# A change to a kernel

A Trainium2 kernel in raw Bass for eight cores. Each change is traced through the code before it is run; then its result is given, and at the end why.

## The inputs

From the reference program:

~~~python
kernel_name = 'mk_seq_postln_d1_jaxref_1024_d87385'
def setup_inputs(seed: int = 0):
    np.random.seed(seed)
    _w = jnp.asarray
    def _L0_attn_setup():
        import jax, jax.numpy as jnp
        import numpy as np
        SEQ_LEN = 2048
        DIM_EMB = 1024
        DIM_K = 1024
        DIM_V = 1024
        BATCH = 4
        key = jax.random.key(seed)
        kx, kq, kk, kv, ko = jax.random.split(key, 5)
        s = DIM_EMB ** (-0.5)
        return {'x': jax.random.normal(kx, (BATCH, SEQ_LEN, DIM_EMB), dtype=jnp.float32), 'Wq': jax.random.normal(kq, (DIM_EMB, DIM_K), dtype=jnp.float32) * s, 'Wk': jax.random.normal(kk, (DIM_EMB, DIM_K), dtype=jnp.float32) * s, 'Wv': jax.random.normal(kv, (DIM_EMB, DIM_V), dtype=jnp.float32) * s, 'Wo': jax.random.normal(ko, (DIM_V, DIM_V), dtype=jnp.float32) * DIM_V ** (-0.5)}
    _L0_attn_in = _L0_attn_setup()
    def _L0_ffn_setup():
        import jax, jax.numpy as jnp
        import numpy as np
        DIM = 1024
        HIDDEN = 3072
        SCALE = 1.0 / 127.0
        def _dequant(w_int, dtype):
            return w_int.astype(dtype) * jnp.asarray(SCALE, dtype)
        key = jax.random.key(seed)
        k_x, k_g, k_u, k_d = jax.random.split(key, 4)
        x = jax.random.normal(k_x, (4, 2048, DIM), dtype=jnp.float32)
        w_gate = jax.random.randint(k_g, (HIDDEN, DIM), -127, 128, dtype=jnp.int32)
        w_up = jax.random.randint(k_u, (HIDDEN, DIM), -127, 128, dtype=jnp.int32)
        w_down = jax.random.randint(k_d, (DIM, HIDDEN), -127, 128, dtype=jnp.int32)
        return {'x': x, 'w_gate': w_gate, 'w_up': w_up, 'w_down': w_down}
    _L0_ffn_in = _L0_ffn_setup()
    _d = {
        "L0_attn_x": _L0_attn_in["x"],
        "L0_attn_Wq": _L0_attn_in["Wq"],
        "L0_attn_Wk": _L0_attn_in["Wk"],
        "L0_attn_Wv": _L0_attn_in["Wv"],
        "L0_attn_Wo": _L0_attn_in["Wo"],
        "L0_ffn_w_gate": _L0_ffn_in["w_gate"],
        "L0_ffn_w_up": _L0_ffn_in["w_up"],
        "L0_ffn_w_down": _L0_ffn_in["w_down"],
    }
    _x0 = _d["L0_attn_x"]
    _d["L0_attn_x"] = jax.random.normal(jax.random.fold_in(jax.random.key(seed), 1), (16, 2048, 1024), dtype=_x0.dtype)
    del _x0
    return _d
~~~

## The kernel

This version passes the check below.

~~~python
import numpy as np
import concourse.bass as bass
import concourse.mybir as mybir
from concourse.bass_utils import run_bass_kernel_spmd
F32 = mybir.dt.float32
BF16 = mybir.dt.bfloat16
I32 = mybir.dt.int32
AF = mybir.ActivationFunctionType
ALU = mybir.AluOpType
AX = mybir.AxisListType
P = 128
S = 2048
D = 1024
H = 3072
NT = S // P
ND = D // P
NH = H // P
NG = NT // 4
SEQ_PER_CORE = 2
N_CORES = 8
NU = SEQ_PER_CORE * NT
NB = SEQ_PER_CORE * NG
INV_SQRT_DK = 1.0 / 32.0
DEQ = 1.0 / 127.0
EPS = 1e-5
KB = 1024
NXR = 3
NXT = 6
NV = 18
NE = 3
LAG = 2
NTP = 4
NHP = NH // 2
NBLK = NU // 2
ITS = ([(hp, tp) for tp0 in (0, 2) for hp in (0, 1) for tp in (tp0, tp0 + 1)]
       + [(hp, tp) for hp in range(2, NHP) for tp in range(NTP)])
NIT = len(ITS)
G_MM = 14
G_DVE = 12
G_ACT = 6
D_MM = 7
D_DVE = 8
LEAD = 10
def q_index(G, m):
    return m if G == 0 else step_index(4 * (G - 1) + m // 2) + m % 2
def step_index(u):
    return 8 + 4 * min(u, NU - 4) + 2 * max(u - (NU - 4), 0)
def v_index(u, h):
    return step_index(u) + (2 if u < NU - 4 else 0) + h
def build_program():
    nc = bass.Bass("TRN2", target_bir_lowering=False)
    x_d = nc.dram_tensor("x", [SEQ_PER_CORE, S, D], F32, kind="ExternalInput")
    xt_d = nc.dram_tensor("xt", [SEQ_PER_CORE, NG, P, ND, 512], F32, kind="ExternalInput")
    wqt_d = nc.dram_tensor("wqt", [2, 4, P, 2, 512], F32, kind="ExternalInput")
    wkt_d = nc.dram_tensor("wkt", [2, 4, P, 2, 512], F32, kind="ExternalInput")
    wvt_d = nc.dram_tensor("wvt", [2, 4, P, 2, 512], F32, kind="ExternalInput")
    wo_d = nc.dram_tensor("wo", [2, 4, P, 2, 512], F32, kind="ExternalInput")
    wgu_d = nc.dram_tensor("wgu", [NH, P, 2, ND, P], I32, kind="ExternalInput")
    wdt_d = nc.dram_tensor("wdt", [12, P, 4, 512], I32, kind="ExternalInput")
    out_d = nc.dram_tensor("out", [SEQ_PER_CORE, S, D], F32, kind="ExternalOutput")
    y_dram = nc.dram_tensor("ydram", [SEQ_PER_CORE * S, D], F32, kind="Internal")
    ybf_dram = nc.dram_tensor("ybf", [SEQ_PER_CORE * S, D], BF16, kind="Internal")
    wdx_dram = nc.dram_tensor("wdx", [12, P, 7, 512], BF16, kind="Internal")
    h_dram = nc.dram_tensor("hdram", [NBLK, P, NH, 256], BF16, kind="Internal")
    PS = nc.alloc_psum_tensor("PS", [P, 4096], F32)
    avail = nc.sbuf_bytes_remaining - 1024
    backing = nc.alloc_sbuf_tensor("backing", [P, avail], mybir.dt.uint8)
    base = nc.lookup_mloc(backing).addr
    def at(name, off, shape, dtype):
        return nc.alloc_sbuf_tensor_at(name, list(shape), dtype, offset=base + off)
    def bank(k, width=512):
        return PS[:, k * 512:k * 512 + width]
    identb = at("identb", 0, [P, P], BF16)
    maskb = at("maskb", 256, [P, P], BF16)
    nmax = at("nmax", 512, [P, 4], F32)
    rs = at("rs", 544, [P, 4], F32)
    ri = at("ri", 576, [P, 4], F32)
    mhalf = at("mhalf", 608, [P, 1], F32)
    stats = at("stats", 640, [P, 2, 2, 6], F32)
    mv = at("mv", 736, [P, 2, 2], F32)
    ve = at("ve", 768, [P, 2], F32)
    rstd = at("rstd", 800, [P, 2], F32)
    shift = at("shift", 832, [P, 2], F32)
    xr = [at(f"xr{i}", 2 * KB + 4 * KB * i, [P, D], F32) for i in range(NXR)]
    R = 14 * KB
    A = at("A", R, [P, ND, D], BF16)
    B = at("B", R + 16 * KB, [P, ND, D], BF16)
    wq = [at(f"wq{i}", R + 32 * KB + 8 * KB * i, [P, ND, 512], BF16) for i in range(2)]
    wk = [at(f"wk{i}", R + 130 * KB + 8 * KB * i, [P, ND, 512], BF16) for i in range(2)]
    wv = [at(f"wv{i}", R + 96 * KB + 8 * KB * i, [P, ND, 512], BF16) for i in range(2)]
    wo = [at(f"wo{i}", R + 112 * KB + 8 * KB * i, [P, ND, 512], BF16) for i in range(2)]
    xT = [at(f"xT{i}", R + 48 * KB + 8 * KB * i, [P, ND, 512], BF16) for i in range(NXT)]
    qT = [at(f"qT{i}", R + 32 * KB + 8 * KB * i, [P, ND, 512], BF16) for i in range(2)]
    V = [at(f"v{i}", R + (96 + 2 * i) * KB, [P, D], BF16) for i in range(NV)]
    E = [at(f"E{i}", o * KB, [P, S], BF16) for i, o in enumerate((146, 150, 154))]
    ET = [at(f"ET{i}", o * KB, [P, NT, P], BF16) for i, o in enumerate((158, 162, 166))]
    WA = [at(f"wa{i}", (14 + 14 * i) * KB, [P, 2, ND, P], BF16) for i in range(2)]
    WB = [at(f"wb{i}", (18 + 14 * i) * KB, [P, 2, ND, P], BF16) for i in range(2)]
    WS = [[at(f"ws{i}{j}", (22 + 14 * i + 2 * j) * KB, [P, 2, 4, P], BF16) for j in range(3)] for i in range(2)]
    ra = [at(f"ra{i}", o * KB, [P, ND, 512], BF16) for i, o in enumerate((170, 78, 198, 94))]
    rb = [at(f"rb{i}", o * KB, [P, ND, 512], BF16) for i, o in enumerate((178, 86, 102, 122))]
    ys = [[at(f"ys{i}{j}", o * KB, [P, 4, 512], BF16) for j, o in enumerate(of)]
          for i, of in enumerate(((186, 190, 194), (46, 50, 138), (110, 114, 118), (130, 134, 142)))]
    tmp = [at(f"tmp{i}", o * KB, [P, 512], F32) for i, o in enumerate([42, 44, 158, 160, *range(54, 70, 2)])]
    Tg, Cg, Tu, Cu, s12, s21 = [tmp[2 * i:2 * i + 2] for i in range(6)]
    wst = at("wst", 70 * KB, [P, 7, 512], BF16)
    hst = [at(f"hst{i}", o * KB, [P, 4, 2, 256], BF16) for i, o in enumerate((146, 154, 166))]
    def wd_comp(name, of):
        return [at(f"{name}{i}", o * KB, [P, 4, 512], BF16) for i, o in enumerate(of)]
    wd12 = wd_comp("wd12", (14, 18, 22))
    wd21 = wd_comp("wd21", (150, 162, 170))
    wds0 = wd_comp("wds0", (174, 178, 182))
    wd22 = wd_comp("wd22", (186, 190, 194))
    wd11 = wd_comp("wd11", (46, 50, 78))
    wds21 = wd_comp("wds21", (82, 86, 90))
    wds12 = wd_comp("wds12", (138, 102, 106))
    wd_all = (wd12, wd21, wds0, wd22, wd11, wds21, wds12)
    wd_place = (1, 2, 6, 3, 0, 5, 4)
    hb = [at(f"hb{i}", o * KB, [P, NH, 256], BF16) for i, o in enumerate((110, 122, 54))]
    hs = [[at(f"hs{i}{j}", o * KB, [P, 12, P], BF16) for j, o in enumerate(of)]
          for i, of in enumerate(((198, 201, 10), (134, 142, 146), (66, 69, 72)))]
    dT = [at(f"dT{i}", (42 + 2 * i) * KB, [P, 512], F32) for i in range(2)]
    xd = [at(f"xd{i}", o * KB, [P, D], F32) for i, o in enumerate((2, 6, 28, 32))]
    def sem(name):
        return nc.alloc_semaphore(name=name)
    wq_in = [[sem(f"wq_in{a}{i}") for i in range(4)] for a in range(2)]
    wk_in = [[sem(f"wk_in{a}{i}") for i in range(4)] for a in range(2)]
    wv_in = [[sem(f"wv_in{a}{i}") for i in range(4)] for a in range(2)]
    wo_in = [[sem(f"wo_in{a}{i}") for i in range(4)] for a in range(2)]
    xt_in = [sem(f"xt_in{i}") for i in range(NXT)]
    w_in = [sem(f"w_in{i}") for i in range(2)]
    wd_in = [sem(f"wd_in{i}") for i in range(7)]
    wst_in = sem("wst_in")
    wst_out = sem("wst_out")
    xr_in = [sem(f"xr_in{i}") for i in range(NXR)]
    yt_in = [sem(f"yt_in{i}") for i in range(NTP)]
    xd_in = [sem(f"xd_in{i}") for i in range(4)]
    hb_in = [sem(f"hb_in{i}") for i in range(3)]
    h_out = [sem(f"h_out{i}") for i in range(3)]
    et_in = [sem(f"et_in{i}") for i in range(NE)]
    y_out = [sem(f"y_out{i}") for i in range(NXR)]
    yb_out = [sem(f"yb_out{i}") for i in range(NXR)]
    o_out = [sem(f"o_out{i}") for i in range(4)]
    pe_wp = sem("pe_wp")
    pe_proj = sem("pe_proj")
    pe_sc = sem("pe_sc")
    pe_att = sem("pe_att")
    pe_gu = sem("pe_gu")
    pe_dn = sem("pe_dn")
    act_wp = sem("act_wp")
    act_proj = sem("act_proj")
    act_exp = sem("act_exp")
    act_g = sem("act_g")
    act_d = sem("act_d")
    act_nrm = sem("act_nrm")
    dve_wp = sem("dve_wp")
    dve_nmax = sem("dve_nmax")
    dve_ri = sem("dve_ri")
    dve_res = sem("dve_res")
    dve_d = sem("dve_d")
    dve_st = sem("dve_st")
    dve_mv = sem("dve_mv")
    dve_nrm = sem("dve_nrm")
    dve_g = sem("dve_g")
    dve_yc = sem("dve_yc")
    dve_hs = sem("dve_hs")
    pool_const = sem("pool_const")
    pool_w = sem("pool_w")
    pool_yc = sem("pool_yc")
    pool_ws = sem("pool_ws")
    pool_shift = sem("pool_shift")
    pool_ve = sem("pool_ve")
    pool_rstd = sem("pool_rstd")
    def y_stores(u):
        return 16 * (u // NXR + 1)
    def h_stores(it, sl):
        return 16 * ((it - sl) // 3 + 1)
    def pe_program(e):
        for p in range(2):
            lw, rw = (wq, wk) if p == 0 else (wv, wo)
            l_in, r_in = (wq_in, wk_in) if p == 0 else (wv_in, wo_in)
            for quad in range(4):
                a, b = divmod(quad, 2)
                first = (4 * p + quad) % 2 * 4
                for kc in range(ND):
                    if quad < 3 and kc % 2 == 0:
                        e.wait_ge(l_in[a][kc // 2], 16)
                        e.wait_ge(r_in[b][kc // 2], 16)
                    for i in range(4):
                        if kc == 0 and 4 * p + quad >= 2:
                            done = 2 * (4 * p + quad - 2) + i // 2 + 1
                            e.wait_ge(dve_wp if i % 2 else act_wp, done)
                        mm = e.matmul(bank(first + i), lw[a][:, kc, i * P:(i + 1) * P], rw[b][:, kc, :],
                                      start=kc == 0, stop=kc == ND - 1)
                        if kc == ND - 1:
                            mm.then_inc(pe_wp, 1)
        def project_q(G, m):
            n = q_index(G, m)
            if m == 0:
                e.wait_ge(xt_in[G % NXT], 16 * (G // NXT + 1))
            if n == 0:
                e.wait_ge(act_wp, 16)
                e.wait_ge(dve_wp, 16)
            if n >= 2:
                e.wait_ge(act_proj, n - 1)
            for dc in range(ND):
                mm = e.matmul(bank(4 + (n + 1) % 2), A[:, dc, m * P:(m + 1) * P], xT[G % NXT][:, dc, :],
                              start=dc == 0, stop=dc == ND - 1)
            mm.then_inc(pe_proj, 1)
        def project_v(u):
            c = (u % 4) * P
            for h in range(2):
                n = v_index(u, h)
                e.wait_ge(act_proj, n - 1)
                for dc in range(ND):
                    mm = e.matmul(bank(4 + (n + 1) % 2), xT[(u // 4) % NXT][:, dc, c:c + P],
                                  B[:, dc, h * 512:(h + 1) * 512], start=dc == 0, stop=dc == ND - 1)
                mm.then_inc(pe_proj, 1)
        def scores(u):
            s, t = divmod(u, NT)
            g, j = divmod(t, 4)
            q = qT[(u // 4) % 2]
            e.wait_ge(act_proj, q_index(u // 4, ND - 1) + 1)
            if u == 0:
                e.wait_ge(pool_const, 2)
            else:
                e.wait_ge(act_exp, u)
            for c in range(g + 1):
                w = 512 if c < g else (j + 1) * P
                for dc in range(ND):
                    mm = e.matmul(bank(c, w), q[:, dc, j * P:(j + 1) * P], xT[(4 * s + c) % NXT][:, dc, 0:w],
                                  start=dc == 0, stop=dc == ND - 1)
                    if c == g and dc == 0:
                        e.matmul(PS[:, c * 512 + j * P:c * 512 + (j + 1) * P], identb[:], maskb[:],
                                 start=False, stop=False)
            mm.then_inc(pe_sc, 1)
        def attend(u):
            s, t = divmod(u, NT)
            e.wait_ge(et_in[u % NE], 16 * (u // NE + 1))
            e.wait_ge(act_proj, v_index(u, 1) + 1)
            if u > 0:
                e.wait_ge(dve_res, u)
            for h in range(2):
                for k in range(t + 1):
                    mm = e.matmul(bank(6 + h), ET[u % NE][:, k, :], V[(s * NT + k) % NV][:, h * 512:(h + 1) * 512],
                                  start=k == 0, stop=k == t)
            mm.then_inc(pe_att, 1)
        for m in range(ND):
            project_q(0, m)
        for u in range(NU):
            if u // 4 + 1 < NB:
                project_q(u // 4 + 1, 2 * (u % 4))
                project_q(u // 4 + 1, 2 * (u % 4) + 1)
            project_v(u)
            scores(u)
            if u >= LAG:
                attend(u - LAG)
        for u in range(NU - LAG, NU):
            attend(u)
        def gate_up(it):
            hp, tp = ITS[it]
            b = hp % 2
            bk = [bank((6 * it + j) % 8) for j in range(6)]
            gp, gq, up, uq, gr, ur = bk
            M = it * G_DVE
            def product(out, w, y, start):
                for dc in range(4):
                    mm = e.matmul(out, w[:, dc, :], y[:, dc, :], start=start and dc == 0, stop=dc == 3,
                                  skip_group_check=not start)
                mm.then_inc(pe_gu, 1)
            def w_ready(n):
                if tp == 0:
                    e.wait_ge(pool_w, 5 * hp + n)
            if tp == 0:
                e.wait_ge(w_in[b], 32 * (hp // 2 + 1))
            if hp == 0:
                if tp < 2:
                    e.wait_ge(dve_yc, tp + 1)
                else:
                    e.wait_ge(pool_yc, tp - 1)
            if it == 0:
                e.wait_ge(act_exp, NU)
                e.wait_ge(act_proj, v_index(NU - 1, 1) + 1)
            if it == 1:
                e.wait_ge(dve_res, NU)
            if it >= 2:
                e.wait_ge(dve_g, M - 2 * G_DVE + 10)
            product(gp, WA[b][:, 0, 0:4], rb[tp][:, 0:4], True)
            if it >= 2:
                e.wait_ge(dve_g, M - 2 * G_DVE + 12)
            product(gq, WB[b][:, 0, 4:8], ra[tp][:, 4:8], True)
            if it >= 1:
                e.wait_ge(dve_g, M - G_DVE + 7)
            product(up, WA[b][:, 1, 0:4], rb[tp][:, 0:4], True)
            if it >= 1:
                e.wait_ge(dve_g, M - G_DVE + 8)
            product(uq, WB[b][:, 1, 4:8], ra[tp][:, 4:8], True)
            if it >= 1:
                e.wait_ge(dve_g, M - G_DVE + 9)
            w_ready(1)
            product(gr, WS[b][0][:, 0], ys[tp][0], True)
            if it >= 1:
                e.wait_ge(dve_g, M - G_DVE + 11)
            product(ur, WS[b][0][:, 1], ys[tp][0], True)
            e.wait_ge(act_g, it * G_ACT + 1)
            w_ready(2)
            product(gp, WS[b][2][:, 0], rb[tp][:, 4:8], False)
            e.wait_ge(dve_g, M + 1)
            w_ready(3)
            product(gq, WS[b][1][:, 0], ra[tp][:, 0:4], False)
            e.wait_ge(act_g, it * G_ACT + 2)
            product(up, WS[b][2][:, 1], rb[tp][:, 4:8], False)
            e.wait_ge(dve_g, M + 2)
            product(uq, WS[b][1][:, 1], ra[tp][:, 0:4], False)
            e.wait_ge(act_g, it * G_ACT + 3)
            w_ready(4)
            product(gp, WA[b][:, 0, 4:8], ys[tp][2], False)
            e.wait_ge(act_g, it * G_ACT + 4)
            w_ready(5)
            product(gq, WB[b][:, 0, 0:4], ys[tp][1], False)
            e.wait_ge(dve_g, M + 5)
            product(up, WA[b][:, 1, 4:8], ys[tp][2], False)
            e.wait_ge(dve_g, M + 6)
            product(uq, WB[b][:, 1, 0:4], ys[tp][1], False)
        def down(blk):
            p, q, r = [bank(3 * (blk % 2) + j) for j in range(3)]
            h, (h0, h1, h2) = hb[blk % 3], hs[blk % 3]
            M = blk * D_DVE
            def product(out, a, w, start):
                for hc in range(12):
                    if blk == 0 and hc % 4 == 0:
                        e.wait_ge(wd_in[wd_all.index(w)], 16 * (hc // 4 + 1))
                    mm = e.matmul(out, a[:, hc, :], w[hc // 4][:, hc % 4, :],
                                  start=start and hc == 0, stop=hc == 11,
                                  skip_group_check=not start)
                mm.then_inc(pe_dn, 1)
            e.wait_ge(hb_in[blk % 3], 16 * (blk // 3 + 1))
            if blk == 0:
                e.wait_ge(dve_g, (NIT - 2) * G_DVE + 10)
            elif blk == 1:
                e.wait_ge(dve_g, (NIT - 1) * G_DVE + 11)
            else:
                e.wait_ge(dve_d, M - 2 * D_DVE + 7)
            product(p, h[:, 0:12, 0:P], wd12, True)
            if blk == 0:
                e.wait_ge(dve_g, (NIT - 2) * G_DVE + 12)
            elif blk >= 2:
                e.wait_ge(dve_d, M - 2 * D_DVE + 8)
            product(q, h[:, 12:24, P:256], wd21, True)
            if blk == 0:
                e.wait_ge(dve_g, (NIT - 1) * G_DVE + 7)
            e.wait_ge(dve_hs, 5 * blk + 1)
            product(r, h0, wds0, True)
            e.wait_ge(act_d, blk + 1)
            e.wait_ge(dve_hs, 5 * blk + 2)
            product(p, h1, wd22, False)
            e.wait_ge(dve_d, M + 1)
            e.wait_ge(dve_hs, 5 * blk + 3)
            product(q, h2, wd11, False)
            e.wait_ge(dve_d, M + 5)
            e.wait_ge(dve_hs, 5 * blk + 4)
            product(p, h[:, 12:24, 0:P], wds21, False)
            e.wait_ge(dve_d, M + 6)
            e.wait_ge(dve_hs, 5 * blk + 5)
            product(q, h[:, 0:12, P:256], wds12, False)
        for it in range(NIT):
            gate_up(it)
        for blk in range(NBLK):
            down(blk)
    def act_program(e):
        for p in range(2):
            dst = A if p == 0 else B
            for quad in range(4):
                a, b = divmod(quad, 2)
                for i in (0, 2):
                    k = 4 * (4 * p + quad) + i
                    e.wait_ge(pe_wp, k + 1)
                    e.activation(dst[:, a * 4 + i, b * 512:(b + 1) * 512], bank(k % 8), AF.Copy,
                                 scale=INV_SQRT_DK if p == 0 else 1.0).then_inc(act_wp, 1)
        def evict(n, dst):
            e.wait_ge(pe_proj, n + 1)
            e.copy(dst, bank(4 + (n + 1) % 2)).then_inc(act_proj, 1)
        for m in range(ND):
            evict(q_index(0, m), qT[0][:, m, :])
        for u in range(NU):
            G = u // 4 + 1
            if G < NB:
                for m in (2 * (u % 4), 2 * (u % 4) + 1):
                    evict(q_index(G, m), qT[G % 2][:, m, :])
            for h in range(2):
                evict(v_index(u, h), V[u % NV][:, h * 512:(h + 1) * 512])
            es = u % NE
            w = (u % NT + 1) * P
            e.wait_ge(dve_nmax, u + 1)
            if u >= NE:
                e.wait_ge(et_in[es], 16 * (u // NE))
            e.activation(E[es][:, 0:w], PS[:, 0:w], AF.Exp, bias=nmax[:, u % 4:u % 4 + 1], scale=1.0,
                         accum_out=rs[:, u % 4:u % 4 + 1]).then_inc(act_exp, 1)
        for it in range(NIT):
            k = it % 2
            gp, gq, up, uq, gr, ur = [bank((6 * it + j) % 8) for j in range(6)]
            M = it * G_MM
            e.wait_ge(pe_gu, M + 1)
            e.copy(Tg[k][:], gp).then_inc(act_g, 1)
            e.wait_ge(pe_gu, M + 3)
            if it >= 2:
                e.wait_ge(dve_g, (it - 1) * G_DVE)
            e.copy(Tu[k][:], up).then_inc(act_g, 1)
            e.wait_ge(pe_gu, M + 7)
            e.activation(s12[k][:], gp, AF.Silu, scale=DEQ).then_inc(act_g, 1)
            e.wait_ge(pe_gu, M + 8)
            e.activation(s21[k][:], gq, AF.Silu, scale=DEQ).then_inc(act_g, 1)
            e.wait_ge(dve_g, it * G_DVE + 7)
            e.activation(gr, Cg[k][:], AF.Silu, scale=DEQ).then_inc(act_g, 1)
            e.wait_ge(dve_g, it * G_DVE + 8)
            e.activation(ur, Tg[k][:], AF.Silu, scale=DEQ).then_inc(act_g, 1)
        for blk in range(NBLK):
            e.wait_ge(pe_dn, blk * D_MM + 1)
            if blk >= 2:
                e.wait_ge(dve_d, (blk - 2) * D_DVE + 4)
            e.copy(dT[blk % 2][:], bank(3 * (blk % 2))).then_inc(act_d, 1)
            for v in (2 * blk, 2 * blk + 1):
                r = xd[v % 4]
                e.wait_ge(pool_shift, v + 1)
                e.activation(r[:], r[:], AF.Identity, bias=shift[:, v % 2:v % 2 + 1],
                             scale=rstd[:, v % 2:v % 2 + 1]).then_inc(act_nrm, 1)
    def dve_program(e):
        for p in range(2):
            dst = A if p == 0 else B
            for quad in range(4):
                a, b = divmod(quad, 2)
                for i in (1, 3):
                    k = 4 * (4 * p + quad) + i
                    e.wait_ge(pe_wp, k + 1)
                    e.tensor_scalar_mul(dst[:, a * 4 + i, b * 512:(b + 1) * 512], bank(k % 8),
                                        INV_SQRT_DK if p == 0 else 1.0).then_inc(dve_wp, 1)
        def row_stats(r, sl, h):
            return e.bn_stats(stats[:, sl, h, :], r[:, h * 512:(h + 1) * 512])
        def normalise(r, L):
            sl = L % 2
            e.wait_ge(dve_st, L + 1)
            if L >= 2:
                e.wait_ge(pool_ve, L - 1)
            e.bn_aggr(mv[:, sl, :], stats[:, sl, :, :].rearrange("p a c -> p (a c)")).then_inc(dve_mv, 1)
            e.wait_ge(pool_rstd, L + 1)
            e.tensor_scalar(r[:], r[:], mv[:, sl, 0:1], rstd[:, sl:sl + 1],
                            ALU.subtract, ALU.mult).then_inc(dve_nrm, 1)
        def attended(u):
            r = xr[u % NXR]
            q4 = u % 4
            e.wait_ge(act_exp, u + 1)
            e.reciprocal(ri[:, q4:q4 + 1], rs[:, q4:q4 + 1]).then_inc(dve_ri, 1)
            e.wait_ge(pe_att, u + 1)
            e.wait_ge(dve_ri, u + 1)
            e.wait_ge(xr_in[u % NXR], 16 * (u // NXR + 1))
            e.scalar_tensor_tensor(r[:], PS[:, 3072:4096], ri[:, q4:q4 + 1], r[:],
                                   ALU.mult, ALU.add).then_inc(dve_res, 1)
            e.wait_ge(dve_res, u + 1)
            row_stats(r, u % 2, 0)
            row_stats(r, u % 2, 1).then_inc(dve_st, 1)
            normalise(r, u)
        def y_sum(tp, op):
            a, b, (t0, t1, t2) = ra[tp], rb[tp], ys[tp]
            if op == 0:
                e.wait_ge(yt_in[tp], 128)
                e.tensor_tensor(t2[:], a[:, 4:8, :], b[:, 4:8, :], ALU.add)
            elif op == 1:
                e.tensor_tensor(t0[:], a[:, 0:4, :], b[:, 4:8, :], ALU.add)
            elif op == 2:
                e.tensor_tensor(t1[:], a[:, 0:4, :], b[:, 0:4, :], ALU.add)
            elif op == 3:
                e.tensor_tensor(a[:, 4:8, :], a[:, 4:8, :], a[:, 0:4, :], ALU.subtract)
            else:
                e.tensor_tensor(b[:, 0:4, :], b[:, 0:4, :], b[:, 4:8, :], ALU.subtract).then_inc(dve_yc, 1)
        for u in range(NU):
            e.wait_ge(pe_sc, u + 1)
            if u >= 4:
                e.wait_ge(act_exp, u - 3)
            e.reduce_max(nmax[:, u % 4:u % 4 + 1], PS[:, 0:(u % NT + 1) * P], axis=AX.X,
                         negate=True).then_inc(dve_nmax, 1)
            if u >= LAG:
                attended(u - LAG)
            if 20 <= u < 25:
                y_sum(0, u - 20)
            if u >= NU - 5:
                y_sum(1, u - (NU - 5))
        for u in range(NU - LAG, NU):
            attended(u)
        def gate_up(it):
            k = it % 2
            gp, gq, up, uq, gr, ur = [bank((6 * it + j) % 8) for j in range(6)]
            M = it * G_MM
            A0 = it * G_ACT
            M0 = it * G_DVE
            h = hst[it % 3]
            def two(ap):
                return ap.rearrange("p (a b) -> p a b", a=2)
            e.wait_ge(pe_gu, M + 2)
            e.wait_ge(act_g, A0 + 1)
            e.tensor_tensor(Tg[k][:], gq, Tg[k][:], ALU.add).then_inc(dve_g, 1)
            e.wait_ge(pe_gu, M + 4)
            e.wait_ge(act_g, A0 + 2)
            e.tensor_tensor(Tu[k][:], uq, Tu[k][:], ALU.add).then_inc(dve_g, 1)
            e.wait_ge(pe_gu, M + 5)
            e.wait_ge(dve_g, M0 + 1)
            e.tensor_tensor(Tg[k][:], gr, Tg[k][:], ALU.add).then_inc(dve_g, 1)
            e.wait_ge(pe_gu, M + 6)
            e.wait_ge(dve_g, M0 + 2)
            e.tensor_tensor(Tu[k][:], ur, Tu[k][:], ALU.add).then_inc(dve_g, 1)
            e.wait_ge(pe_gu, M + 9)
            e.wait_ge(act_g, A0 + 3)
            if it >= 3:
                e.wait_ge(h_out[it % 3], h_stores(it - 3, it % 3))
            e.tensor_tensor(h[:, 2:4, 0, :], two(up), two(s12[k][:]), ALU.mult).then_inc(dve_g, 1)
            e.wait_ge(pe_gu, M + 10)
            e.wait_ge(act_g, A0 + 4)
            e.tensor_tensor(h[:, 0:2, 1, :], two(uq), two(s21[k][:]), ALU.mult).then_inc(dve_g, 1)
            e.wait_ge(pe_gu, M + 11)
            e.wait_ge(dve_g, M0 + 3)
            e.tensor_tensor(Cg[k][:], Tg[k][:], gp, ALU.subtract).then_inc(dve_g, 1)
            e.wait_ge(pe_gu, M + 12)
            e.tensor_tensor(Tg[k][:], Tg[k][:], gq, ALU.subtract).then_inc(dve_g, 1)
            e.wait_ge(pe_gu, M + 13)
            e.wait_ge(dve_g, M0 + 4)
            e.tensor_tensor(Cu[k][:], Tu[k][:], up, ALU.subtract).then_inc(dve_g, 1)
            e.wait_ge(dve_g, M0 + 9)
            e.wait_ge(act_g, A0 + 5)
            e.tensor_tensor(h[:, 0:2, 0, :], two(Cu[k][:]), two(gr), ALU.mult).then_inc(dve_g, 1)
            e.wait_ge(pe_gu, M + 14)
            e.tensor_tensor(Tu[k][:], Tu[k][:], uq, ALU.subtract).then_inc(dve_g, 1)
            e.wait_ge(dve_g, M0 + 11)
            e.wait_ge(act_g, A0 + 6)
            e.tensor_tensor(h[:, 2:4, 1, :], two(Tu[k][:]), two(ur), ALU.mult).then_inc(dve_g, 1)
        for it in range(NIT):
            gate_up(it)
        def h_sums(blk, ops):
            h, (h0, h1, h2) = hb[blk % 3], hs[blk % 3]
            a11, a21, a12, a22 = h[:, 0:12, 0:P], h[:, 0:12, P:256], h[:, 12:24, 0:P], h[:, 12:24, P:256]
            for op in ops:
                if op == 0:
                    e.wait_ge(hb_in[blk % 3], 16 * (blk // 3 + 1))
                    if blk >= 3:
                        e.wait_ge(pe_dn, (blk - 3) * D_MM + 5)
                    e.tensor_tensor(h0[:], a11, a22, ALU.add).then_inc(dve_hs, 1)
                elif op == 1:
                    e.tensor_tensor(h1[:], a11, a12, ALU.add).then_inc(dve_hs, 1)
                elif op == 2:
                    e.tensor_tensor(h2[:], a21, a22, ALU.add).then_inc(dve_hs, 1)
                elif op == 3:
                    e.tensor_tensor(a12, a22, a12, ALU.subtract).then_inc(dve_hs, 1)
                else:
                    e.tensor_tensor(a21, a11, a21, ALU.subtract).then_inc(dve_hs, 1)
        def down(blk):
            p, q, r = [bank(3 * (blk % 2) + j) for j in range(3)]
            T = dT[blk % 2]
            K = DEQ * DEQ
            va, vb = 2 * blk, 2 * blk + 1
            xa, xb = xd[va % 4], xd[vb % 4]
            lo, hi = slice(0, 512), slice(512, 1024)
            M = blk * D_MM
            M0 = blk * D_DVE
            e.wait_ge(pe_dn, M + 2)
            e.wait_ge(act_d, blk + 1)
            e.tensor_tensor(T[:], q, T[:], ALU.add).then_inc(dve_d, 1)
            if blk + 1 < NBLK:
                h_sums(blk + 1, (0, 1))
            e.wait_ge(pe_dn, M + 3)
            e.wait_ge(dve_d, M0 + 1)
            e.tensor_tensor(T[:], r, T[:], ALU.add).then_inc(dve_d, 1)
            e.wait_ge(dve_d, M0 + 2)
            e.wait_ge(xd_in[va % 4], 16 * (va // 4 + 1))
            e.scalar_tensor_tensor(xa[:, lo], T[:], K, xa[:, lo], ALU.mult, ALU.add).then_inc(dve_d, 1)
            e.wait_ge(xd_in[vb % 4], 16 * (vb // 4 + 1))
            e.scalar_tensor_tensor(xb[:, hi], T[:], K, xb[:, hi], ALU.mult, ALU.add).then_inc(dve_d, 1)
            e.wait_ge(pe_dn, M + 4)
            e.scalar_tensor_tensor(xa[:, hi], p, K, xa[:, hi], ALU.mult, ALU.add).then_inc(dve_d, 1)
            e.wait_ge(pe_dn, M + 5)
            e.scalar_tensor_tensor(xb[:, lo], q, K, xb[:, lo], ALU.mult, ALU.add).then_inc(dve_d, 1)
            e.wait_ge(dve_d, M0 + 6)
            row_stats(xa, va % 2, 1)
            row_stats(xb, vb % 2, 0)
            e.wait_ge(pe_dn, M + 6)
            e.scalar_tensor_tensor(xa[:, lo], p, -K, xa[:, lo], ALU.mult, ALU.add).then_inc(dve_d, 1)
            e.wait_ge(dve_d, M0 + 7)
            row_stats(xa, va % 2, 0).then_inc(dve_st, 1)
            aggregate(va)
            e.wait_ge(pe_dn, M + 7)
            e.scalar_tensor_tensor(xb[:, hi], q, -K, xb[:, hi], ALU.mult, ALU.add).then_inc(dve_d, 1)
            e.wait_ge(dve_d, M0 + 8)
            row_stats(xb, vb % 2, 1).then_inc(dve_st, 1)
            aggregate(vb)
            if blk + 1 < NBLK:
                h_sums(blk + 1, (2, 3, 4))
        def aggregate(v):
            sl = v % 2
            e.wait_ge(dve_st, NU + v + 1)
            if v >= 2:
                e.wait_ge(pool_shift, v - 1)
            e.bn_aggr(mv[:, sl, :], stats[:, sl, :, :].rearrange("p a c -> p (a c)")).then_inc(dve_mv, 1)
        h_sums(0, range(5))
        for blk in range(NBLK):
            down(blk)
    def pool_program(e):
        def load_half(w, src, done, a):
            for i in range(4):
                e.dma_start(out=w[a][:, 2 * i:2 * i + 2, :], in_=src.ap()[a, i]).then_inc(done[a][i], 16)
        for i in range(4):
            e.dma_start(out=wq[0][:, 2 * i:2 * i + 2, :], in_=wqt_d.ap()[0, i]).then_inc(wq_in[0][i], 16)
            e.dma_start(out=wk[0][:, 2 * i:2 * i + 2, :], in_=wkt_d.ap()[0, i]).then_inc(wk_in[0][i], 16)
        load_half(wk, wkt_d, wk_in, 1)
        load_half(wq, wqt_d, wq_in, 1)
        load_half(wv, wvt_d, wv_in, 0)
        load_half(wo, wo_d, wo_in, 0)
        load_half(wo, wo_d, wo_in, 1)
        load_half(wv, wvt_d, wv_in, 1)
        def load_xt(G):
            e.dma_start(out=xT[G % NXT][:], in_=xt_d.ap()[G // NG, G % NG]).then_inc(xt_in[G % NXT], 16)
        def load_w(hp):
            b = hp % 2
            e.dma_start(out=WA[b][:], in_=wgu_d.ap()[2 * hp]).then_inc(w_in[b], 16)
            e.dma_start(out=WB[b][:], in_=wgu_d.ap()[2 * hp + 1]).then_inc(w_in[b], 16)
        def w_sum(hp, op):
            b = hp % 2
            a11, a12 = WA[b][:, :, 0:4, :], WA[b][:, :, 4:8, :]
            a21, a22 = WB[b][:, :, 0:4, :], WB[b][:, :, 4:8, :]
            if op == 0:
                e.wait_ge(w_in[b], 32 * (hp // 2 + 1))
                e.tensor_tensor(WS[b][0][:], a11, a22, ALU.add).then_inc(pool_w, 1)
            elif op == 1:
                e.tensor_tensor(WS[b][2][:], a11, a12, ALU.add).then_inc(pool_w, 1)
            elif op == 2:
                e.tensor_tensor(WS[b][1][:], a21, a22, ALU.add).then_inc(pool_w, 1)
            elif op == 3:
                e.tensor_tensor(a12, a22, a12, ALU.subtract).then_inc(pool_w, 1)
            else:
                e.tensor_tensor(a21, a11, a21, ALU.subtract).then_inc(pool_w, 1)
        def y_sums(tp):
            a, b, (t0, t1, t2) = ra[tp], rb[tp], ys[tp]
            e.wait_ge(yt_in[tp], 128)
            e.tensor_tensor(t2[:], a[:, 4:8, :], b[:, 4:8, :], ALU.add)
            e.tensor_tensor(t0[:], a[:, 0:4, :], b[:, 4:8, :], ALU.add)
            e.tensor_tensor(t1[:], a[:, 0:4, :], b[:, 0:4, :], ALU.add)
            e.tensor_tensor(a[:, 4:8, :], a[:, 4:8, :], a[:, 0:4, :], ALU.subtract)
            e.tensor_tensor(b[:, 0:4, :], b[:, 0:4, :], b[:, 4:8, :], ALU.subtract).then_inc(pool_yc, 1)
        def wd_sums(n):
            if n >= 1:
                e.wait_ge(wst_out, 16 * n)
            e.dma_start(out=wst[:, 0:4, :], in_=wdt_d.ap()[n]).then_inc(wst_in, 16)
            e.wait_ge(wst_in, 16 * (n + 1))
            e.tensor_tensor(wst[:, 4, :], wst[:, 0, :], wst[:, 1, :], ALU.add)
            e.tensor_tensor(wst[:, 5, :], wst[:, 2, :], wst[:, 3, :], ALU.add)
            e.tensor_tensor(wst[:, 6, :], wst[:, 0, :], wst[:, 3, :], ALU.add)
            e.tensor_tensor(wst[:, 1, :], wst[:, 1, :], wst[:, 3, :], ALU.subtract)
            e.tensor_tensor(wst[:, 2, :], wst[:, 2, :], wst[:, 0, :], ALU.subtract).then_inc(pool_ws, 1)
            e.wait_ge(pool_ws, n + 1)
            e.dma_start(out=wdx_dram.ap()[n], in_=wst[:]).then_inc(wst_out, 16)
        for G in range(NG):
            load_xt(G)
        e.memset(mhalf[:], -0.5)
        e.memset(identb[:], 0.0)
        e.memset(maskb[:], 0.0).then_inc(pool_const, 1)
        e.wait_ge(pool_const, 1)
        e.affine_select(out=identb[:], in_=identb[:], compare_op=ALU.not_equal, fill=1.0, base=0,
                        pattern=[[-1, P]], channel_multiplier=1)
        e.affine_select(out=maskb[:], in_=maskb[:], compare_op=ALU.is_ge, fill=-1e30, base=0,
                        pattern=[[-1, P]], channel_multiplier=1).then_inc(pool_const, 1)
        def norm_scale(L):
            sl = L % 2
            e.wait_ge(dve_mv, L + 1)
            if L >= 2:
                e.wait_ge(dve_nrm, L - 1)
            e.tensor_scalar_add(ve[:, sl:sl + 1], mv[:, sl, 1:2], EPS).then_inc(pool_ve, 1)
            e.wait_ge(pool_ve, L + 1)
            e.tensor_tensor(rstd[:, sl:sl + 1], ve[:, sl:sl + 1], mhalf[:], ALU.pow).then_inc(pool_rstd, 1)
        def attended(u):
            norm_scale(u)
            e.wait_ge(dve_nrm, u + 1)
            e.dma_start(out=ybf_dram.ap()[u * P:(u + 1) * P, :], in_=xr[u % NXR][:]).then_inc(yb_out[u % NXR], 16)
        for u in range(NU):
            if u in (4, 6):
                load_xt(u // 2 + 2)
            if u in (NT, NT + 2):
                e.wait_ge(pe_sc, NT)
                load_xt(6 + (u - NT) // 2)
            if u == NU - 4:
                e.wait_ge(pe_proj, q_index(NB - 1, ND - 1) + 1)
                load_w(0)
            if u >= LAG:
                attended(u - LAG)
            if u >= NU - 3:
                for op in ((0, 1), (2, 3), (4,))[u - (NU - 3)]:
                    w_sum(0, op)
        e.wait_ge(pe_proj, v_index(NU - 1, 1) + 1)
        load_w(1)
        for u in range(NU - LAG, NU):
            attended(u)
        for op in range(5):
            w_sum(1, op)
        e.wait_ge(pe_att, NU)
        y_sums(2)
        y_sums(3)
        for hp in range(2, NHP):
            last = max(it for it in range(NIT) if ITS[it][0] == hp - 2)
            e.wait_ge(pe_gu, (last + 1) * G_MM)
            load_w(hp)
            for op in range(5):
                w_sum(hp, op)
            if hp < 8:
                wd_sums(2 * hp - 4)
                wd_sums(2 * hp - 3)
        def norm_shift(v):
            sl = v % 2
            e.wait_ge(dve_mv, NU + v + 1)
            if v >= 2:
                e.wait_ge(act_nrm, v - 1)
            else:
                e.wait_ge(dve_nrm, NU)
            e.tensor_scalar_add(ve[:, sl:sl + 1], mv[:, sl, 1:2], EPS).then_inc(pool_ve, 1)
            e.wait_ge(pool_ve, NU + v + 1)
            e.tensor_tensor(rstd[:, sl:sl + 1], ve[:, sl:sl + 1], mhalf[:], ALU.pow).then_inc(pool_rstd, 1)
            e.wait_ge(pool_rstd, NU + v + 1)
            e.tensor_scalar(shift[:, sl:sl + 1], mv[:, sl, 0:1], rstd[:, sl:sl + 1], -1.0,
                            ALU.mult, ALU.mult).then_inc(pool_shift, 1)
        for v in range(NU):
            norm_shift(v)
    def sp_program(e):
        def load_x(u):
            if u >= NXR:
                e.wait_ge(y_out[u % NXR], y_stores(u - NXR))
                e.wait_ge(yb_out[u % NXR], y_stores(u - NXR))
            e.dma_start(out=xr[u % NXR][:], in_=x_d.ap()[u // NT, (u % NT) * P:(u % NT + 1) * P, :]
                        ).then_inc(xr_in[u % NXR], 16)
        def y_piece(r):
            tp, i = divmod(r, 8)
            dst = (rb if i >= 4 else ra)[tp]
            e.wait_ge(yb_out[r % NXR], y_stores(r))
            e.dma_start_transpose(dst[:, :, (i % 4) * P:(i % 4 + 1) * P],
                                  ybf_dram.ap()[r * P:(r + 1) * P, :]).then_inc(yt_in[tp], 16)
        def transpose(u):
            es = u % NE
            e.wait_ge(act_exp, u + 1)
            if u >= NE:
                e.wait_ge(pe_att, u - NE + 1)
            t = u % NT
            e.dma_start_transpose(ET[es][:, 0:t + 1, :], E[es][:, 0:(t + 1) * P]).then_inc(et_in[es], 16)
        def store_y(u):
            e.wait_ge(dve_nrm, u + 1)
            e.dma_start(out=y_dram.ap()[u * P:(u + 1) * P, :], in_=xr[u % NXR][:]).then_inc(y_out[u % NXR], 16)
        e.wait_ge(xt_in[0], 16)
        for u in range(NU):
            load_x(u)
            transpose(u)
            if u >= LAG:
                store_y(u - LAG)
            if LEAD <= u < LEAD + 20:
                y_piece(u - LEAD)
        e.wait_ge(pe_sc, NU)
        for r in range(20, 28):
            y_piece(r)
        store_y(NU - 2)
        e.wait_ge(pe_att, NU)
        for r in range(28, NU - 1):
            y_piece(r)
        store_y(NU - 1)
        y_piece(NU - 1)
        def store_h(it):
            hp, tp = ITS[it]
            e.wait_ge(dve_g, (it + 1) * G_DVE)
            e.dma_start(out=h_dram.ap()[4 * tp:4 * tp + 4, :, 2 * hp:2 * hp + 2, :]
                        .rearrange("b p c t -> p b (c t)"),
                        in_=hst[it % 3][:].rearrange("p b c t -> p b (c t)")).then_inc(h_out[it % 3], 16)
        def load_h(blk):
            for sl in range(3):
                e.wait_ge(h_out[sl], h_stores(NIT - NTP + blk // 4, sl))
            if blk >= 3:
                e.wait_ge(pe_dn, (blk - 2) * D_MM)
            e.dma_start(out=hb[blk % 3][:], in_=h_dram.ap()[blk]).then_inc(hb_in[blk % 3], 16)
        def load_wd(k):
            c, n = divmod(k, 3)
            e.wait_ge(wst_out, 16 * 12)
            e.dma_start(out=wd_all[c][n][:], in_=wdx_dram.ap()[4 * n:4 * n + 4, :, wd_place[c], :]
                        .rearrange("h p d -> p h d")).then_inc(wd_in[c], 16)
        def load_y(v):
            if v < 4:
                for sl in range(NXR):
                    e.wait_ge(y_out[sl], y_stores(max(u for u in range(NU) if u % NXR == sl)))
                    e.wait_ge(yb_out[sl], y_stores(max(u for u in range(NU) if u % NXR == sl)))
            else:
                e.wait_ge(o_out[v % 4], 16 * (v // 4))
            e.dma_start(out=xd[v % 4][:], in_=y_dram.ap()[v * P:(v + 1) * P, :]).then_inc(xd_in[v % 4], 16)
        def store_out(v):
            e.wait_ge(act_nrm, v + 1)
            e.dma_start(out=out_d.ap()[v // NT, (v % NT) * P:(v % NT + 1) * P, :],
                        in_=xd[v % 4][:]).then_inc(o_out[v % 4], 16)
        for it in range(NIT):
            store_h(it)
            if it == NIT - 8:
                load_y(0)
                load_y(1)
            if it >= NIT - 5 and it < NIT - 1:
                e.wait_ge(pe_gu, (it + 1) * G_MM)
                for k in range(*((0, 5), (5, 12), (12, 19), (19, 21))[it - (NIT - 5)]):
                    load_wd(k)
            if it == NIT - 2:
                load_h(0)
        load_h(1)
        load_h(2)
        load_y(2)
        load_y(3)
        for blk in range(NBLK):
            store_out(2 * blk)
            store_out(2 * blk + 1)
            if blk + 3 < NBLK:
                load_h(blk + 3)
            if blk + 2 < NBLK:
                load_y(2 * blk + 4)
                load_y(2 * blk + 5)
        for sl in range(4):
            e.wait_ge(o_out[sl], 16 * (NU // 4))
    with nc.Block() as block:
        block.tensor(pe_program)
        block.scalar(act_program)
        block.vector(dve_program)
        block.gpsimd(pool_program)
        block.sync(sp_program)
    return nc
def halves(w):
    return np.ascontiguousarray(w.reshape(4, 2, P, 2, 512).transpose(3, 0, 2, 1, 4))
def kernel(L0_attn_x, L0_attn_Wq, L0_attn_Wk, L0_attn_Wv, L0_attn_Wo,
           L0_ffn_w_gate, L0_ffn_w_up, L0_ffn_w_down):
    x = np.ascontiguousarray(np.asarray(L0_attn_x, dtype=np.float32))
    nb = x.shape[0]
    xt = np.ascontiguousarray(x.reshape(nb, NG, 512, ND, P).transpose(0, 1, 4, 3, 2))
    wqt = halves(np.asarray(L0_attn_Wq, dtype=np.float32).T)
    wkt = halves(np.asarray(L0_attn_Wk, dtype=np.float32).T)
    wvt = halves(np.asarray(L0_attn_Wv, dtype=np.float32).T)
    wo = halves(np.asarray(L0_attn_Wo, dtype=np.float32))
    wg = np.asarray(L0_ffn_w_gate, dtype=np.int32).reshape(NH, P, ND, P).transpose(0, 3, 2, 1)
    wu = np.asarray(L0_ffn_w_up, dtype=np.int32).reshape(NH, P, ND, P).transpose(0, 3, 2, 1)
    wgu = np.ascontiguousarray(np.stack([wg, wu], axis=2))
    wdt = np.ascontiguousarray(np.asarray(L0_ffn_w_down, dtype=np.int32).T.reshape(2, 12, P, 2, 512)
                               .transpose(1, 2, 0, 3, 4)).reshape(12, P, 4, 512)
    nc = build_program()
    in_maps = []
    for c in range(N_CORES):
        q = slice(c * SEQ_PER_CORE, (c + 1) * SEQ_PER_CORE)
        in_maps.append({"x": x[q], "xt": xt[q], "wqt": wqt, "wkt": wkt, "wvt": wvt, "wo": wo,
                        "wgu": wgu, "wdt": wdt})
    res = run_bass_kernel_spmd(nc, in_maps, core_ids=list(range(N_CORES)))
    out = np.concatenate([r["out"] for r in res.results], axis=0)
    return out.astype(np.float32)
~~~

## The check

Each version is built for the chip and then run in the instruction-level simulator with its race detector on. The run must end, and the outputs must be finite and agree with the reference within bounds. A version can fail by a data race, a semaphore race, a deadlock, NaN or inf, wrong values, a read of memory that it has not written, or a refusal by the build. The simulator fills memory that was never written with NaN and refuses most reads of bytes that still belong to an earlier tile. The race detector takes semaphore waits and drains, with what follows from them, as order. Queue order serves between TensorE's matmuls and transposes, except in the row-tile case below; on another engine it does not order a compute instruction's write after an earlier compute instruction's read, whatever the distance. It also counts as data races, when nothing orders them, two engines on one PSUM bank and 32-partition quadrant, reads included; two matmuls from different row tiles of one tiling mode into one bank and quadrant; and two Pool instructions in which different Q7 cores both read or both write the same 16 partitions, the cores being counted from each operand's start partition. A wait on an engine's compute instruction covers its earlier compute instructions. Most reads of SBUF or PSUM bytes last written under another tensor's name are refused, padding included.

## Change 1, to the kernel above

~~~diff
--- before.py
+++ after.py
@@ -162,12 +162,13 @@
     dve_mv = sem("dve_mv")
     dve_nrm = sem("dve_nrm")
     dve_g = sem("dve_g")
+    dve_w = sem("dve_w")
+    dve_ws = sem("dve_ws")
     dve_yc = sem("dve_yc")
     dve_hs = sem("dve_hs")
     pool_const = sem("pool_const")
     pool_w = sem("pool_w")
     pool_yc = sem("pool_yc")
-    pool_ws = sem("pool_ws")
     pool_shift = sem("pool_shift")
     pool_ve = sem("pool_ve")
     pool_rstd = sem("pool_rstd")
@@ -269,8 +270,10 @@
                                   skip_group_check=not start)
                 mm.then_inc(pe_gu, 1)
             def w_ready(n):
-                if tp == 0:
+                if tp == 0 and hp < 2:
                     e.wait_ge(pool_w, 5 * hp + n)
+                elif tp == 0:
+                    e.wait_ge(dve_w, 5 * (hp - 2) + n)
             if tp == 0:
                 e.wait_ge(w_in[b], 32 * (hp // 2 + 1))
             if hp == 0:
@@ -531,8 +534,36 @@
             e.wait_ge(dve_g, M0 + 11)
             e.wait_ge(act_g, A0 + 6)
             e.tensor_tensor(h[:, 2:4, 1, :], two(Tu[k][:]), two(ur), ALU.mult).then_inc(dve_g, 1)
+        def w_sum(hp, op):
+            b = hp % 2
+            a11, a12 = WA[b][:, :, 0:4, :], WA[b][:, :, 4:8, :]
+            a21, a22 = WB[b][:, :, 0:4, :], WB[b][:, :, 4:8, :]
+            if op == 0:
+                e.wait_ge(w_in[b], 32 * (hp // 2 + 1))
+                e.tensor_tensor(WS[b][0][:], a11, a22, ALU.add).then_inc(dve_w, 1)
+            elif op == 1:
+                e.tensor_tensor(WS[b][2][:], a11, a12, ALU.add).then_inc(dve_w, 1)
+            elif op == 2:
+                e.tensor_tensor(WS[b][1][:], a21, a22, ALU.add).then_inc(dve_w, 1)
+            elif op == 3:
+                e.tensor_tensor(a12, a22, a12, ALU.subtract).then_inc(dve_w, 1)
+            else:
+                e.tensor_tensor(a21, a11, a21, ALU.subtract).then_inc(dve_w, 1)
+        def wd_sums(n):
+            e.wait_ge(wst_in, 16 * (n + 1))
+            e.tensor_tensor(wst[:, 4, :], wst[:, 0, :], wst[:, 1, :], ALU.add)
+            e.tensor_tensor(wst[:, 5, :], wst[:, 2, :], wst[:, 3, :], ALU.add)
+            e.tensor_tensor(wst[:, 6, :], wst[:, 0, :], wst[:, 3, :], ALU.add)
+            e.tensor_tensor(wst[:, 1, :], wst[:, 1, :], wst[:, 3, :], ALU.subtract)
+            e.tensor_tensor(wst[:, 2, :], wst[:, 2, :], wst[:, 0, :], ALU.subtract).then_inc(dve_ws, 1)
         for it in range(NIT):
             gate_up(it)
+            hp, tp = divmod(it, NTP)
+            if 1 <= hp <= NHP - 2 and tp >= 1:
+                for op in ((0, 1), (2, 3), (4,))[tp - 1]:
+                    w_sum(hp + 1, op)
+            if 2 <= hp <= 7 and tp in (0, 2):
+                wd_sums(2 * hp - 4 + tp // 2)
         def h_sums(blk, ops):
             h, (h0, h1, h2) = hb[blk % 3], hs[blk % 3]
             a11, a21, a12, a22 = h[:, 0:12, 0:P], h[:, 0:12, P:256], h[:, 12:24, 0:P], h[:, 12:24, P:256]
@@ -642,17 +673,11 @@
             e.tensor_tensor(t1[:], a[:, 0:4, :], b[:, 0:4, :], ALU.add)
             e.tensor_tensor(a[:, 4:8, :], a[:, 4:8, :], a[:, 0:4, :], ALU.subtract)
             e.tensor_tensor(b[:, 0:4, :], b[:, 0:4, :], b[:, 4:8, :], ALU.subtract).then_inc(pool_yc, 1)
-        def wd_sums(n):
+        def load_wst(n):
             if n >= 1:
                 e.wait_ge(wst_out, 16 * n)
             e.dma_start(out=wst[:, 0:4, :], in_=wdt_d.ap()[n]).then_inc(wst_in, 16)
-            e.wait_ge(wst_in, 16 * (n + 1))
-            e.tensor_tensor(wst[:, 4, :], wst[:, 0, :], wst[:, 1, :], ALU.add)
-            e.tensor_tensor(wst[:, 5, :], wst[:, 2, :], wst[:, 3, :], ALU.add)
-            e.tensor_tensor(wst[:, 6, :], wst[:, 0, :], wst[:, 3, :], ALU.add)
-            e.tensor_tensor(wst[:, 1, :], wst[:, 1, :], wst[:, 3, :], ALU.subtract)
-            e.tensor_tensor(wst[:, 2, :], wst[:, 2, :], wst[:, 0, :], ALU.subtract).then_inc(pool_ws, 1)
-            e.wait_ge(pool_ws, n + 1)
+            e.wait_ge(dve_ws, n + 1)
             e.dma_start(out=wdx_dram.ap()[n], in_=wst[:]).then_inc(wst_out, 16)
         for G in range(NG):
             load_xt(G)
@@ -703,11 +728,9 @@
             last = max(it for it in range(NIT) if ITS[it][0] == hp - 2)
             e.wait_ge(pe_gu, (last + 1) * G_MM)
             load_w(hp)
-            for op in range(5):
-                w_sum(hp, op)
             if hp < 8:
-                wd_sums(2 * hp - 4)
-                wd_sums(2 * hp - 3)
+                load_wst(2 * hp - 4)
+                load_wst(2 * hp - 3)
         def norm_shift(v):
             sl = v % 2
             e.wait_ge(dve_mv, NU + v + 1)
~~~

### Trace

1. The hunks, in order.
 - Semaphores: `dve_w` and `dve_ws` are added and `pool_ws` is removed.
 - PE `w_ready`: for `hp >= 2` the wait moves from `pool_w` to `dve_w >= 5*(hp-2)+n`.
 - DVE gains `w_sum` (reads and writes WA, WB, WS) and `wd_sums` (on `wst`). Both are called between `gate_up(it)` calls under `hp, tp = divmod(it, NTP)`.
 - Pool `wd_sums` becomes `load_wst`: it waits `wst_out`, loads, waits `dve_ws >= n+1`, and stores.
 - The Pool loop over `hp` in 2..11 loses its five `w_sum` calls and now calls `load_w(hp)`, then two `load_wst` for `hp < 8`.

2. Names and legality. `pool_ws` was used only in the old `wd_sums`, so nothing printed still refers to it. The net cost is one semaphore, and a count of the `sem` calls gives somewhat over a hundred, under the 256 on the core, of which some are reserved. The moved operations are bf16 SBUF `tensor_tensor` calls on all 128 partitions, starting at partition 0. VectorE may do these, and both inputs start in the same quadrant. No buffer is new.

3. Iteration numbering. `ITS` begins (0,0),(0,1),(1,0),(1,1),(0,2),(0,3),(1,2),(1,3), and from it = 8 it is (2,0),(2,1) and so on. So `divmod(it, 4)` matches `ITS` from it = 8 on. Before that it differs: it = 5, 6, 7 count as hp = 1, tp = 1, 2, 3 and trigger `w_sum(2, ·)`. The last use of hp 0 is it = 5, and of hp 1 it = 7.

4. First trip, it = 5. Does DVE overwrite WS[0] while PE still reads it? `gate_up(5)` on DVE contains `e.wait_ge(pe_gu, M + 14)`, with M = 70, so pe_gu >= 84, which is every product of it = 5. Then `w_sum(2, 0)` waits w_in[0] >= 32*(2//2+1) = 64. Pool issues `load_w(2)` once pe_gu >= (5+1)*14 = 84 and needs nothing from DVE for it. That wait can be met, and PE's reads are finished.

5. Do ops 3 and 4 overwrite operands still being read by earlier ops? For hp = 2, ops 0 and 1 follow it = 5, ops 2 and 3 follow it = 6, and op 4 follows it = 7. Op 3 writes a12, which op 1 read; `gate_up(6)` lies between them and waits on its own later `dve_g` increments, which cover op 1. Op 4 writes a21, read by op 2, with `gate_up(7)` between. These pairs are ordered by those waits.

6. PE at it = 8, hp = 2, waits dve_w >= 1 to 5. All five increments have been issued after it = 5, 6 and 7, so it = 8 can run. After `gate_up(8)` DVE has hp = 2, tp = 0 and calls `wd_sums(2*2-4+0)` = `wd_sums(0)`, waiting wst_in >= 16. Pool, after `load_w(2)`, issues the load in `load_wst(0)`, so the wait is met. dve_ws becomes 1, and Pool issues the store.

7. Inside `wd_sums`, the first op reads wst[:, 1] and the fourth writes it with no wait between; wst[:, 2] has the same shape in the second and fifth. By the check's wording, queue order on DVE does not order a write after an earlier read. Against this, the unchanged `h_sums(0, range(5))` on DVE reads a12 in op 1 and writes a12 in op 3 with no wait, and that version is stated to pass. The report therefore seems unlikely, though the wording leaves it possible.

8. Pool continues with `load_wst(1)`: it waits wst_out >= 16, which the store of step 6 supplies, issues the load, and stops at `e.wait_ge(dve_ws, n + 1)`, that is dve_ws >= 2. Behind it in Pool's queue comes the hp = 3 trip with `load_w(3)`.

9. Who raises dve_ws to 2? Only `wd_sums(1)` on DVE, called at hp = 2, tp = 2, so after `gate_up(10)`. Before that, at it = 9, divmod gives (2, 1), and `1 <= hp <= NHP - 2 and tp >= 1` holds. DVE calls `w_sum(3, 0)` with b = 1 and `e.wait_ge(w_in[b], 32 * (hp // 2 + 1))`, that is w_in[1] >= 64.

10. Who raises w_in[1] to 64? `load_w(1)` gave 32 from its two DMAs. The other 32 come from `load_w(3)` alone; nothing else increments `w_in`. `load_w(3)` sits behind the wait of step 8 on Pool. Its own pe_gu >= 8*14 = 112 is already met, but Pool never reaches it.

11. The cycle is closed: DVE holds at w_in[1] >= 64 after `gate_up(9)`, Pool holds at dve_ws >= 2, and each needs the other to move on. Could either wait be met from an early value? w_in[1] stands at 32 and dve_ws at 1, so no timing opens it. PE stops within it = 10 at dve_g M + 1, ACT stops after it, and SP stops at `store_h(10)`.

12. Remaining places. Reloading WA[0] for hp = 4 waits for pe_gu of it = 11, and PE's `dve_w` waits put DVE's sums before that. The `wst` store follows dve_ws, and its reload follows wst_out. Neither place shows a fault, though the first lies beyond the stop.

13. Weighing. The hang is certain on every schedule, since it rests on program order in two queues and on counts with a single source each. The unwaited read-then-write in `wd_sums(0)` would come slightly earlier, but the same form in `h_sums` is accepted. Expected: the run stops with DVE and Pool waiting on each other at it = 9.

Verdict before the run: it deadlocks (chance of passing: 2 in 100).

### Result

The version deadlocked.

~~~text
DeadlockException: Deadlock detected!
simulate(): machine quiescent with 5 timeline(s) still parked — deadlock:
  Core 0: DVE waits for PL, PL waits for DVE.
  Core 0: DVE is stuck at I-10096 (EventSemaphore, just before kernel.py:543): w_in1 (Sem139) is 32 and must be >= 64. PL I-12483 (DMACopy, kernel.py:651) would add 16, but comes 3 instructions after I-12480, where PL is stuck; 9 more instructions would add to it.
  Core 0: PL is stuck at I-12480 (EventSemaphore, just before kernel.py:681): dve_ws (Sem201) is 1 and must be >= 2. DVE I-10141 (TensorTensor, kernel.py:558) would add 1, but comes 45 instructions after I-10096, where DVE is stuck; 10 more instructions would add to it.
  Core 0: SP is stuck at I-13109 (EventSemaphore, just before kernel.py:792): dve_g (Sem199) is 120 and must be >= 132. DVE I-10101 (TensorTensor, kernel.py:503) would add 1, but comes 5 instructions after I-10096, where DVE is stuck; 455 more instructions would add to it.
  Core 0: PE is stuck at I-3802 (EventSemaphore, just before kernel.py:269): dve_g (Sem199) is 120 and must be >= 121. DVE I-10101 (TensorTensor, kernel.py:503) would add 1, but comes 5 instructions after I-10096, where DVE is stuck; 455 more instructions would add to it.
  Core 0: ACT is stuck at I-8556 (EventSemaphore, just before kernel.py:415): pe_gu (Sem183) is 147 and must be >= 148. PE I-3806 (Matmult, kernel.py:269) would add 1, but comes 4 instructions after I-3802, where PE is stuck; 524 more instructions would add to it.
~~~

## Trying a fix

Steps 8 to 11 found it. DVE parks before line 543 because w_in1 is 32 of 64, and the missing DMAs in load_w(3) stand behind Pool's wait at line 681, where dve_ws is 1 of 2. wd_sums(2*hp-3) must precede w_sum(hp+1, 0).

~~~diff
--- before.py
+++ after.py
@@ -560,9 +560,9 @@
             gate_up(it)
             hp, tp = divmod(it, NTP)
+            if 2 <= hp <= 7 and tp < 2:
+                wd_sums(2 * hp - 4 + tp)
             if 1 <= hp <= NHP - 2 and tp >= 1:
                 for op in ((0, 1), (2, 3), (4,))[tp - 1]:
                     w_sum(hp + 1, op)
-            if 2 <= hp <= 7 and tp in (0, 2):
-                wd_sums(2 * hp - 4 + tp // 2)
         def h_sums(blk, ops):
             h, (h0, h1, h2) = hb[blk % 3], hs[blk % 3]
~~~

DVE now serves both wst loads of a trip before it waits for load_w(hp+1), matching Pool's order for every hp from 2 to 7. The weight reload waits only for products of hp-1, already issued before that point. Counts and buffers stay the same. The remaining risk is the unwaited read then write of wst[:, 1] and wst[:, 2] on DVE; h_sums has that form and passes, so it weighs little. Chance of passing: 86 in 100.

The patched version passed the check.

The run confirms the new order: both `wd_sums` calls of a trip come before `w_sum(hp + 1, 0)`, and the version passes; it was not run on a chip. The patch cures the fault and adds no wait. All 12 `wst` sums stay on DVE, so nothing of the change is lost; it gives up only the spacing, since a trip's second `wst` sum now follows tp = 1 together with two weight sums. No other place needs mending.

## Why change 1 failed

The deciding rule comes from the code: each queue runs in order, so two waits hang when each needs an increment queued behind the other. An increment queued behind a wait that can itself be met does no harm: in the patched version `wd_sums(1)` needs a load that stands behind Pool's wait for `dve_ws >= 1`.

Before the change Pool did both kinds of sum itself, right after the loads that fed them, so no such cross wait existed.

A chip would hang too (not run): the Trainium skill's page on debugging hangs lists unsatisfiable semaphore waits as a cause.

The trace in hindsight. The verdict was right. Steps 8 to 11 decided it, and the message bears them out, step 11's remark on PE, ACT and SP included: PE waits for M + 1 and ACT for its `pe_gu` count within it = 10, and SP stands in `store_h(10)`. Recounting gives 84 for it = 5, 112 for it = 7 and 110 semaphores. In step 3, "Before that it differs" holds only for it = 2 to 5, since `divmod(it, 4)` agrees with `ITS` at it = 0, 1, 6 and 7; the verdict does not rest on it.

Step 7's doubt is settled for the simulator: `wd_sums(0)` ran before the stop without a report, and the patched version keeps the same unwaited read-then-write and passes. On a chip that order was not run.

To carry over. When work moves from one queue to another but the loads that feed it stay behind, write both queues' orders side by side over a middle trip and check that no two waits each need an increment queued behind the other. Here Pool's trips hp = 2 and 3 beside DVE's calls from it = 5 to it = 10 were enough.
